# A change to a kernel

A Trainium2 kernel in raw Bass. Each change is traced through the code before it is run; then its result is given, and at the end why.

## The inputs

From the reference program:

~~~python
kernel_name = 'mk_xattn_ffn_d2_seqx_r8_806e46'
~~~

The reference program's inputs, by name, type and shape:

~~~text
x: float32 [4, 256, 256]
itok_BxS_13_99985: int32 [4, 256]
ctx_2048: float32 [4, 256, 256]
mask_BxS2_bk0: bool [4, 256]
L0_ffn_gate_w: float32 [32, 256]
L0_ffn_w11: float32 [32, 128, 256]
L0_ffn_w33: float32 [32, 128, 256]
L0_ffn_w22: float32 [32, 256, 128]
L0_ffn_sw1: float32 [256, 256]
L0_ffn_sw2: float32 [256, 256]
L0_ffn_sw3: float32 [256, 256]
L1_ffn_router_w: float32 [256, 8]
L1_ffn_gate_up_w: float32 [8, 256, 256]
L1_ffn_down_w: float32 [8, 128, 256]
L1_ffn_shared_gate_w: float32 [256, 128]
L1_ffn_shared_up_w: float32 [256, 128]
L1_ffn_shared_down_w: float32 [128, 256]
~~~

## The kernel

This version passes the check below. Parts that the changes do not touch are left out, as marked.

~~~python
from contextlib import ExitStack
import concourse.bass as bass
from concourse import mybir
P = 128
F32 = mybir.dt.float32
F32R = mybir.dt.float32r
I32 = mybir.dt.int32
U32 = mybir.dt.uint32
U8 = mybir.dt.uint8
ALU = mybir.AluOpType
ACT = mybir.ActivationFunctionType
AX_X = mybir.AxisListType.X
EPS = 1e-5
VOCAB = 12500
ROUTE_SCALE = 2.5
GROUPS, TOP_GROUPS, TOP_K0, TOP_K1 = 8, 4, 6, 2
MASKED = 1e30
def block_kernel(nc, x_in, tok_in, ctx_in, ctxT_in, mask_in, gate0_in, w0_in, gate1_in, w1_in, out):
    B, S, D = x_in.shape
    T = B * S
    NT = T // P
    HW = T // 2
    TH = NT // 2
    NP = NT // 2
    C = D // P
    NEX, M = ctx_in.shape[:2]
    FC = M // P
    NA = NEX * FC
    U = [w0_in.shape[0], w1_in.shape[0]]
    E = [gate0_in.shape[2], gate1_in.shape[2]]
    SH = [U[0] - E[0], U[1] - E[1]]
    BK = [1, 3]
    GU = 4 * P
    WC = GU + D
# ... lines 35 to 39 left out
    with ExitStack() as stack:
        def sb(name, shape, dt=F32):
            return stack.enter_context(nc.sbuf_tensor(name, shape, dt))
        def sem(name):
            return stack.enter_context(nc.semaphore(name))
        ps = stack.enter_context(nc.psum_tensor("ps", [P, 8, HW], F32))
# ... lines 46 to 49 left out
        def y_bank(c, h):
            return ps[:, 4 + 2 * c + h, :]
# ... lines 52 to 55 left out
        hT = sb("hT", [P, C, T])
# ... lines 57 to 69 left out
        ctxT_hi = sb("ctxT_hi", [P, NEX, C, M], F32R)
        ctxT_lo = sb("ctxT_lo", [P, NEX, C, M], F32R)
# ... lines 72 to 76 left out
        w_hi = sb("w_hi", [P, 2, WC], F32R)
        w_lo = sb("w_lo", [P, 2, WC], F32R)
# ... lines 79 to 83 left out
        act_hi = sb("act_hi", [P, 2, 2, HW], F32R)
        act_lo = sb("act_lo", [P, 2, 2, HW], F32R)
        gate = [sb(f"gate{l}", [P, C, E[l]]) for l in range(2)]
        iota_i = sb("iota_i", [P, E[0]], I32)
        iota_f = sb("iota_f", [P, E[0]])
        scores = sb("scores", [P, NT, E[0]])
        gmax = sb("gmax", [P, NT, GROUPS])
        top_v = sb("top_v", [P, NT, 8])
        top_i = sb("top_i", [P, NT, 8], U32)
        top_f = sb("top_f", [P, NT, 8])
        g_eq = sb("g_eq", [P, NT, GROUPS, TOP_GROUPS])
        g_in = sb("g_in", [P, NT, GROUPS])
        s_in = sb("s_in", [P, NT, E[0]])
        s_cand = sb("s_cand", [P, NT, E[0]])
        w_sum = sb("w_sum", [P, NT])
        w_rec = sb("w_rec", [P, NT])
        at_least = sb("at_least", [P, NT, E[0]])
        tied = sb("tied", [P, NT, E[0]])
        behind = sb("behind", [P, NT, E[0]])
        ctok = [sb(f"ctok{l}", [P, NT, 32]) for l in range(2)]
        ctrn = [sb(f"ctrn{l}", [P, NT, 32]) for l in range(2)]
# ... lines 105 to 120 left out
        ctxT_loaded = [sem(f"ctxT_loaded{e}") for e in range(NEX)]
        ctx_loaded, tok_loaded = sem("ctx_loaded"), sem("tok_loaded")
        mask_loaded, gates_loaded = sem("mask_loaded"), sem("gates_loaded")
        ident_ready, iota_ready, mask_ready = sem("ident_ready"), sem("iota_ready"), sem("mask_ready")
# ... lines 125 to 138 left out
        lo_done = [sem(f"hT_lo_done{k}") for k in range(4)]
        hT_done = [sem(f"hT_done{k}") for k in range(4)]
# ... lines 141 to 144 left out
        act_done = [sem(f"act_done{j}") for j in range(3)]
        act_hi_done = [sem(f"act_hi_done{j}") for j in range(3)]
        act_lo_done = [sem(f"act_lo_done{j}") for j in range(3)]
        down_done = [sem(f"down_done{j}") for j in range(3)]
# ... lines 149 to 152 left out
        wgu_lo = [sem(f"wgu_lo{l}") for l in range(2)]
        wdn_hi = [sem(f"wdn_hi{l}") for l in range(2)]
        wdn_lo = [sem(f"wdn_lo{l}") for l in range(2)]
# ... lines 156 to 162 stand in the diff
        e_done, eT_done, eT_copied, pv_done = sem("e_done"), sem("eT_done"), sem("eT_copied"), sem("pv_done")
        rec_done, escale_done = sem("rec_done"), sem("escale_done")
        stored = sem("stored")
        x_v = x_in.rearrange("b s d -> (b s) d").rearrange("(t p) d -> p t d", p=P)
        out_v = out.rearrange("b s d -> (b s) d").rearrange("(t p) d -> p t d", p=P)
        UNIT_FIRST = [(0, 0), (0, 1), (1, 0), (1, 1)]
# ... lines 169 to 177 stand in the diff
            def load_x(p):
                sp.dma_start(x[:, 2 * p:2 * p + 2, :], x_v[:, 2 * p:2 * p + 2, :]).then_inc(x_loaded[p], 16)
            def load_ctxT(e):
                sp.dma_start(ctxT_sb[:, e, :, :], ctxT_in[e].rearrange("(c p) m -> p c m", p=P))\
                  .then_inc(ctxT_loaded[e], 16)
            def load_w(l, n, s):
                sp.dma_start(w_raw[:, s, :], W[l][n, :, :]).then_inc(w_loaded[l][s], 16)
            def load_w_again(l, n, s):
                sp.wait_ge(wgu_lo[l], n - 1)
                sp.wait_ge(wdn_lo[l], n - 1)
                load_w(l, n, s)
            def load_c_row(l, n, s):
                rows = cT_dram[l].rearrange("(q e) x -> e q x", q=4)
                sp.dma_start(coef[:, s, :, :], rows[n - SH[l], :, :].partition_broadcast(P))\
                  .then_inc(c_loaded[l][s], 16)
            def load_c(l, n, s):
# ... lines 194 to 200 stand in the diff
            load_x(1)
            load_ctxT(0)
            load_x(2)
            load_x(3)
            sp.dma_start(tok[:, :], tok_in.partition_broadcast(P)).then_inc(tok_loaded, 16)
            for e in range(1, NEX):
# ... lines 207 to 209 left out
            sp.dma_start(gate[0][:, :, :], gate0_in).then_inc(gates_loaded, 16)
            sp.dma_start(gate[1][:, :, :], gate1_in).then_inc(gates_loaded, 16)
            sp.dma_start(ctx_sb[:, :, :, :], ctx_in.rearrange("b (c p) d -> p b c d", p=P)).then_inc(ctx_loaded, 16)
            sp.dma_start(mask_w[:, :, :], mask_in.partition_broadcast(P)).then_inc(mask_loaded, 16)
# ... lines 214 to 222 left out
            sp.wait_ge(wgu_lo[0], U[0])
            sp.wait_ge(wdn_lo[0], U[0])
# ... lines 225 to 228 left out
            sp.wait_ge(act_done[1], 2 * U[0])
# ... lines 230 to 235 left out
            for p in range(NP):
                sp.wait_ge(x_new[4], p + 1)
                sp.dma_start(out_v[:, 2 * p:2 * p + 2, :], x[:, 2 * p:2 * p + 2, :]).then_inc(stored, 16)
            sp.wait_ge(stored, 16 * NP)
        @block.gpsimd
        def _(pool):
# ... lines 242 to 244 left out
            pool.affine_select(out=ident[:, :], in_=ident[:, :], compare_op=ALU.not_equal, fill=1.0,
                               base=0, pattern=[[-1, P]], channel_multiplier=1).then_inc(ident_ready, 1)
            pool.iota(iota_i[:, :], pattern=[[1, E[0]]], base=0, channel_multiplier=0).then_inc(iota_ready, 1)
            pool.wait_ge(neghalf_ready, 1)
            def inverse_std(k, p):
                r = slice(2 * p, 2 * p + 2)
                pool.wait_ge(mv_done[k], 2 * p + 2)
                pool.tensor_scalar(veps[:, r], meanvar[:, r, 1], EPS, None, ALU.add).then_inc(ve_done[k], 1)
                pool.wait_ge(ve_done[k], p + 1)
                pool.tensor_tensor(rstd[:, r], veps[:, r], neghalf[:, :], ALU.pow).then_inc(rs_done[k], 1)
                pool.wait_ge(rs_done[k], p + 1)
# ... lines 256 to 289 stand in the diff
                            inverse_std(k, p)
        @block.scalar
        def _(a):
            def round_gate_up(l, q, s, reuse=True):
                a.wait_ge(w_loaded[l][s], 16 * q + 16)
                if reuse:
                    a.wait_ge(gu_done[l + 1], 4 * q + 2 * s - 2)
                a.activation(w_hi[:, s, 0:GU], w_raw[:, s, 0:GU], ACT.Copy).then_inc(wgu_hi[l], 1)
            def round_down(l, q, s, reuse=True):
# ... lines 299 to 306 stand in the diff
                t = 2 * p + 1
                a.wait_ge(sh_done[k], p + 1)
                a.activation(hn[:, t, :], x[:, t, :], ACT.Identity, bias=shift[:, t:t + 1],
                             scale=rstd[:, t:t + 1]).then_inc(h_odd[k], 1)
            def turned_hi(k, h):
                a.wait_ge(h_turned[k], h + 1)
                for c in range(C):
                    a.activation(hT_hi[:, c, half(h)], y_bank(c, h), ACT.Copy).then_inc(hi_done[k], 1)
            def turned_whole(k, h):
                a.wait_ge(h_turned[k], h + 1)
                for c in range(C):
# ... lines 318 to 323 stand in the diff
            def silu(j, g, b, src, fresh=False):
                if not fresh:
                    a.wait_ge(act_done[j], g - 1)
                a.activation(sil[:, b, :], src, ACT.Silu).then_inc(sil_done[j], 1)
            def silu_gate(j, g, b, fresh=False):
                a.wait_ge(gate_done[j], g + 1)
                silu(j, g, b, gate_bank(b), fresh)
# ... lines 331 to 333 left out
            def round_act(j, g, b, n, s, h, reuse=True):
                a.wait_ge(act_done[j], g + 1)
                if reuse:
                    a.wait_ge(down_done[j], 2 * n + h - 3)
                a.activation(act_hi[:, s, h, :], act[:, b, :], ACT.Copy).then_inc(act_hi_done[j], 1)
            def step(l, q, s):
# ... lines 340 to 342 left out
                for h in range(2):
                    if l == 1:
                        silu_gated(2 * n + h, h)
                    else:
                        silu_gate(1, 2 * n + h, h)
                for h in range(2):
                    round_act(l + 1, 2 * n + h, h, n, s, h)
            def tail(l):
                j, k, N = l + 1, BK[l] + 1, U[l]
                g0 = 2 * N - 4
                round_gate_up(l, (N - 1) // 2, (N - 1) % 2)
                round_down(l, (N - 2) // 2, N % 2)
                groups = last_groups(N)
                for first in (0, 2):
                    for g, n, h in groups[first:first + 2]:
                        if l == 1:
                            silu_gated(g, g % 2)
                        else:
# ... lines 361 to 367 stand in the diff
                                norm_odd(k, 0)
                    if first == 0:
                        for g, n, h in groups[0:2]:
                            round_act(j, g, g % 2, n, n % 2, h)
                        round_down(l, (N - 1) // 2, (N - 1) % 2)
# ... lines 373 to 379 stand in the diff
            a.wait_ge(neghalf_ready, 1)
            a.activation(warm[:, :], neghalf[:, :], ACT.Silu)
            norm_odd(0, 0)
            round_ctxT(0)
# ... lines 384 to 386 left out
            norm_odd(0, 3)
            turned_hi(0, 1)
# ... lines 389 to 428 stand in the diff
                    step(0, q, s)
            tail(0)
            for i in range(NT + 2):
# ... lines 432 to 438 left out
                if i >= 1 and i - 1 < NT:
                    t = i - 1
                    a.wait_ge(eT_done, t + 1)
                    a.activation(exT[:, t, :, :], ps[:, 2 + t % 2, 0:M].rearrange("p (c q) -> p c q", c=FC),
                                 ACT.Copy).then_inc(eT_copied, 1)
# ... lines 444 to 456 left out
            a.wait_ge(logits_done[1], 1)
            a.activation(scores[:, :, 0:E[1]], y_bank(1, 0)[:, 0:NT * E[1]].rearrange("p (t e) -> p t e", e=E[1]),
                         ACT.Copy).then_inc(scores_done[1], 1)
            round_act(2, 0, 0, 0, 0, 0, False)
            a.wait_ge(route[1], NT)
            a.activation(probs[:, :, :], top_v[:, :, 0:TOP_K1], ACT.Sigmoid).then_inc(probs_done, 1)
# ... lines 463 to 476 left out
        def _(v):
# ... lines 478 to 498 left out
            def turned_lo(k, h):
                for c in range(C):
                    v.wait_ge(hi_done[k], 2 * h + c + 1)
                    v.tensor_tensor(hT_lo[:, c, half(h)], y_bank(c, h) if k == 0 else hT[:, c, half(h)],
                                    hT_hi[:, c, half(h)].bitcast(F32),
                                    ALU.subtract).then_inc(lo_done[k], 1)
            def rest_gate_up(l, n, s):
                v.wait_ge(wgu_hi[l], n + 1)
                v.tensor_tensor(w_lo[:, s, 0:GU], w_raw[:, s, 0:GU], w_hi[:, s, 0:GU].bitcast(F32),
                                ALU.subtract).then_inc(wgu_lo[l], 1)
            def rest_down(l, n, s):
                v.wait_ge(wdn_hi[l], n + 1)
                v.tensor_tensor(w_lo[:, s, GU:WC], w_raw[:, s, GU:WC], w_hi[:, s, GU:WC].bitcast(F32),
                                ALU.subtract).then_inc(wdn_lo[l], 1)
            def plain(j, g, b, fresh=False):
                v.wait_ge(sil_done[j], g + 1)
                v.wait_ge(gu_done[j], g + 1)
                if not fresh:
                    v.wait_ge(act_lo_done[j], g - 1)
                v.tensor_tensor(act[:, b, :], sil[:, b, :], up_bank(b), ALU.mult).then_inc(act_done[j], 1)
# ... lines 519 to 536 left out
            def routed(l, groups):
# ... lines 538 to 559 left out
            def tail(l):
                k, N = BK[l] + 1, U[l]
# ... lines 562 to 574 left out
            def rest_ctxT(e):
                v.wait_ge(ctx_hi_done, e + 1)
                v.tensor_tensor(ctxT_lo[:, e, :, :], ctxT_sb[:, e, :, :], ctxT_hi[:, e, :, :].bitcast(F32),
                                ALU.subtract).then_inc(ctx_lo_done, 1)
# ... lines 579 to 585 left out
            turned_lo(0, 0)
# ... lines 587 to 589 left out
            for h in range(2):
                v.tensor_scalar(ge1[:, half(h)], tok[:, half(h)], float(PER_EXPERT), None, ALU.is_ge)\
                 .then_inc(ge_done, 1)
                if h == 1:
                    turned_lo(0, 1)
                v.wait_ge(ge_done, 3 * h + 1)
                v.scalar_tensor_tensor(ge2[:, half(h)], tok[:, half(h)], float(2 * PER_EXPERT), ge1[:, half(h)],
                                       ALU.is_ge, ALU.add).then_inc(ge_done, 1)
                v.wait_ge(ge_done, 3 * h + 2)
# ... lines 599 to 702 stand in the diff
            v.tensor_scalar(mask_big[:, :, :], mask_f[:, :, :], -1.0, -MASKED, ALU.add, ALU.mult).then_inc(mask_ready, 1)
            v.tensor_reduce(valid[:, :], mask_f[:, :, :], AX_X, ALU.max).then_inc(mask_ready, 1)
            v.wait_ge(mask_ready, 3)
            with v.Fori(1, U[0] // 2 - 1) as q:
# ... lines 707 to 711 left out
            for i in range(NT + 4):
                if i < NT:
                    b = i // 2
                    v.wait_ge(s_done, i + 1)
                    v.scalar_tensor_tensor(sc1[:, i, :], ps[:, i % 2, 0:M], -float(D) ** -0.5, mask_f[:, b, :],
                                           ALU.mult, ALU.mult).then_inc(sc1_done, 1)
# ... lines 718 to 761 left out
            four = [P, NT, E[1], TOP_K1]
# ... lines 763 to 787 left out
        def _(pe):
            def split_product(dst, w_h, w_l, m_h, m_l, start, stop):
                pe.matmul(dst, w_h, m_h, start=start, stop=False)
                pe.matmul(dst, w_h, m_l, start=False, stop=False)
                return pe.matmul(dst, w_l, m_h, start=False, stop=stop)
            def turn_sums(k, h):
                pe.wait_ge(y_evac[k], 2 * h + 2)
                for t in range(TH * h, TH * h + TH):
                    p = t // 2
                    for c in range(C):
                        at = D * (t % 2) + P * c
                        mm = pe.transpose(y_bank(p % 2, h)[:, at:at + P], yT[:, c, P * t:P * t + P], ident[:, :])
                    if t % 2 == 1:
                        mm.then_inc(y_turned[k], 1)
            def turn_norm(k, h):
                if k in (1, 2):
                    pe.wait_ge(x_new[k], 2 * h + 2)
                elif k == 3:
                    pe.wait_ge(x_new[3], TH * h + TH)
                for t in range(TH * h, TH * h + TH):
                    if t % 2 == 0:
                        pe.wait_ge(h_even[k], t // 2 + 1)
                    else:
                        pe.wait_ge(h_odd[k], t // 2 + 1)
                    for c in range(C):
# ... lines 813 to 824 stand in the diff
                                           hT_lo[:, c, half(h)], c == 0, c == C - 1)
                    if o == 0:
                        mm.then_inc(gate_done[l + 1], 1)
                mm.then_inc(gu_done[l + 1], 1)
            def unit_up(l, n, s, before="routed"):
                pe.wait_ge(wgu_lo[l], n + 1)
                for h in range(2):
                    gate_up(l, 2 * n + h, h, s, h, before)
            def down(j, g, s, h, w_h, w_l, first=False, last=False):
                pe.wait_ge(act_lo_done[j], g + 1)
                for c in range(C):
                    w = slice(P * c, P * c + P)
# ... lines 837 to 846 stand in the diff
                groups = last_groups(N)
                def up(i):
                    g, n, h = groups[i]
                    gate_up(l, g, g % 2, n % 2, h)
                def down_last(i):
                    g, n, h = groups[i]
                    s = n % 2
                    down(j, g, s, h, w_hi[:, s, GU:WC], w_lo[:, s, GU:WC], last=(n == N - 1))
                pe.wait_ge(wgu_lo[l], N)
                up(0)
                up(1)
                unit_down(l, N - 3, (N - 3) % 2)
                up(2)
                pe.wait_ge(wdn_lo[l], N - 1)
                down_last(0)
                pe.wait_ge(wdn_lo[l], N)
                down_last(1)
                up(3)
                turn_sums(k, 0)
                down_last(2)
                if k < 4:
# ... lines 868 to 888 stand in the diff
                for c in range(C):
                    w = slice(P * f, P * f + P)
# ... lines 891 to 939 stand in the diff
                for s in range(2):
                    unit_up(0, 2 * q + s, s)
                    unit_down(0, 2 * q - 1 + s, 1 - s)
            tail(0)
            pe.wait_ge(ctx_loaded, 16)
            def score(t):
                pe.wait_ge(hT_done[2], 2 * (t // TH) + 2)
                if t >= 2:
                    pe.wait_ge(sc1_done, t - 1)
                for c in range(C):
                    mm = pe.matmul(ps[:, t % 2, 0:M], hT[:, c, P * t:P * t + P], ctxT_sb[:, t // 2, c, :],
                                   start=(c == 0), stop=(c == C - 1))
                mm.then_inc(s_done, 1)
            def turn_exp(t):
# ... lines 954 to 956 left out
                for c in range(FC):
                    mm = pe.transpose(ps[:, 2 + t % 2, P * c:P * c + P], ex[:, t, P * c:P * c + P], ident[:, :])
                mm.then_inc(eT_done, 1)
            def readout(t):
                pe.wait_ge(eT_copied, t + 1)
                if t % TH == 0:
                    pe.wait_ge(hT_done[2], 2 * (t // TH) + 2)
                if t % TH >= 2:
                    pe.wait_ge(x_new[3], t - 1)
                for c in range(FC):
                    mm = pe.matmul(y_bank(t % 2, t // TH)[:, 0:D], exT[:, t, c, :], ctx_sb[:, t // 2, c, :],
                                   start=(c == 0), stop=(c == FC - 1))
                mm.then_inc(pv_done, 1)
            score(0)
            score(1)
            for t in range(2, NT + 3):
# ... lines 973 to 976 left out
                if t == 2:
                    turn_norm(2, 1)
                if t >= 3:
                    readout(t - 3)
                if t == NT:
                    turn_norm(3, 0)
            pe.wait_ge(wgu_lo[1], 1)
# ... lines 984 to 993 stand in the diff
            with pe.Fori(1, (U[1] - 2) // 2) as q:
                for s in range(2):
                    unit_up(1, 2 * q + s, s)
                    unit_down(1, 2 * q - 1 + s, 1 - s)
            unit_up(1, U[1] - 3, 0)
            unit_down(1, U[1] - 4, 1)
            tail(1)
def kernel(x, itok_BxS_13_99985, ctx_2048, mask_BxS2_bk0, L0_ffn_gate_w, L0_ffn_w11, L0_ffn_w33, L0_ffn_w22,
# ... lines 1002 to 1009 left out
    def units(gate, up, down):
# ... lines 1011 to 1049 left out
~~~

## The check

Each version is built for the chip and then run in the instruction-level simulator with its race detector on. The run must end, and the outputs must be finite and agree with the reference within bounds. A version can fail by a data race, a semaphore race, a deadlock, NaN or inf, wrong values, a read of memory that it has not written, or a refusal by the build. The simulator fills memory that was never written with NaN and refuses most reads of bytes that still belong to an earlier tile. The race detector takes semaphore waits and drains, with what follows from them, as order. Queue order serves between TensorE's matmuls and transposes, except in the row-tile case below; on another engine it does not order a compute instruction's write after an earlier compute instruction's read, whatever the distance. It also counts as data races, when nothing orders them, two engines on one PSUM bank and 32-partition quadrant, reads included; two matmuls from different row tiles of one tiling mode into one bank and quadrant; and two Pool instructions in which different Q7 cores both read or both write the same 16 partitions, the cores being counted from each operand's start partition. A wait on an engine's compute instruction covers its earlier compute instructions. Most reads of SBUF or PSUM bytes last written under another tensor's name are refused, padding included.

## Change 1, to the kernel above

~~~diff
--- before.py
+++ after.py
@@ -156,7 +156,7 @@
         logits_done = [sem(f"logits_done{l}") for l in range(2)]
         scores_done = [sem(f"scores_done{l}") for l in range(2)]
         route = [sem(f"route_step{l}") for l in range(2)]
-        probs_done = sem("probs_done")
+        probs_done, iota_done = sem("probs_done"), sem("iota_f_done")
         ctrn_done = [sem(f"ctrn_done{l}") for l in range(2)]
         c_stored = [sem(f"c_stored{l}") for l in range(2)]
         s_done, sc1_done, sc2_done = sem("s_done"), sem("sc1_done"), sem("sc2_done")
@@ -169,9 +169,6 @@
         HALF_FIRST = [(0, 0), (1, 0), (0, 1), (1, 1)]
         def last_groups(n_units):
             return [(2 * n_units - 4 + i, n_units - 2 + u, h) for i, (u, h) in enumerate(HALF_FIRST)]
-        a_groups = [(i, u, h) for i, (u, h) in enumerate(HALF_FIRST)]
-        a_groups += [(2 * n + h, n, h) for n in range(2, NA - 2) for h in range(2)]
-        a_groups += last_groups(NA)
         block = stack.enter_context(nc.Block())
         @block.sync
         def _(sp):
@@ -194,7 +191,7 @@
                 sp.wait_ge(act_done[l + 1], 2 * n - 2)
                 load_c_row(l, n, s)
             def store_c(l):
-                sp.wait_ge(ctrn_done[l], 1)
+                sp.wait_ge(ctrn_done[l], 2 - l)
                 sp.dma_start(cT_dram[l], ctrn[l][:, :, :].rearrange("p t j -> p (t j)")).then_inc(c_stored[l], 16)
                 sp.wait_ge(c_stored[l], 16)
             load_x(0)
@@ -256,34 +253,42 @@
                 t = 2 * p + 1
                 pool.tensor_scalar(shift[:, t:t + 1], meanvar[:, t, 0:1], rstd[:, t:t + 1], -1.0,
                                    ALU.mult, ALU.mult).then_inc(sh_done[k], 1)
-            def split_act(j, g, b, n, s, h, reuse):
+            def split_act(j, g, b, s, h, read):
                 pool.wait_ge(act_hi_done[j], g + 1)
-                if reuse:
-                    pool.wait_ge(down_done[j], 2 * n + h - 3)
+                if read is not None:
+                    pool.wait_ge(down_done[j], read)
                 pool.tensor_tensor(act_lo[:, s, h, :], act[:, b, :], act_hi[:, s, h, :].bitcast(F32),
                                    ALU.subtract).then_inc(act_lo_done[j], 1)
+            def split_a(g):
+                split_act(0, g, g % 2, g % 2, g // NA, g - 1 if g % NA >= 2 else None)
             for p in range(NP):
                 inverse_std(0, p)
-            for g, n, h in a_groups[:-1]:
-                split_act(0, g, g % 2, n, n % 2, h, n >= 2)
+            for g in range(NA + 5):
+                split_a(g)
             inverse_std(1, 0)
             inverse_std(1, 1)
-            split_act(0, 2 * NA - 1, 1, NA - 1, 1, 1, True)
+            for g in range(NA + 5, 2 * NA):
+                split_a(g)
             inverse_std(1, 2)
+            split_act(1, 0, 0, 0, 0, None)
             inverse_std(1, 3)
+            split_act(1, 1, 1, 1, 0, None)
+            split_act(1, 2, 0, 0, 1, None)
+            split_act(1, 3, 1, 1, 1, None)
             for l in range(2):
                 j = l + 1
-                for g, (n, h) in enumerate(UNIT_FIRST if l else HALF_FIRST):
-                    split_act(j, g, g % 2, n, n, h, False)
+                if l == 1:
+                    for g, (n, h) in enumerate(UNIT_FIRST):
+                        split_act(j, g, h, n, h, None)
                 with pool.Fori(1, (U[l] - 2) // 2) as q:
                     for s in range(2):
                         for h in range(2):
-                            split_act(j, 4 * q + 2 * s + h, h, 2 * q + s, s, h, True)
+                            split_act(j, 4 * q + 2 * s + h, h, s, h, 4 * q + 2 * s + h - 3)
                 if l == 1:
-                    split_act(j, 2 * U[l] - 6, 0, U[l] - 3, 0, 0, True)
-                    split_act(j, 2 * U[l] - 5, 1, U[l] - 3, 0, 1, True)
+                    split_act(j, 2 * U[l] - 6, 0, 0, 0, 2 * U[l] - 9)
+                    split_act(j, 2 * U[l] - 5, 1, 0, 1, 2 * U[l] - 8)
                 for g, n, h in last_groups(U[l]):
-                    split_act(j, g, g % 2, n, n % 2, h, True)
+                    split_act(j, g, g % 2, n % 2, h, 2 * n + h - 3)
                 if l == 0:
                     for k in (2, 3):
                         for p in range(NP):
@@ -299,8 +304,8 @@
                 if reuse:
                     a.wait_ge(down_done[l + 1], 4 * q + 2 * s - 2)
                 a.activation(w_hi[:, s, GU:WC], w_raw[:, s, GU:WC], ACT.Copy).then_inc(wdn_hi[l], 1)
-            def evac_y(k, j, units, h):
-                a.wait_ge(down_done[j], 2 * units - 2 + 2 * h)
+            def evac_y(k, j, downs, h):
+                a.wait_ge(down_done[j], downs)
                 for c in range(C):
                     a.activation(yT[:, c, half(h)], y_bank(c, h), ACT.Copy).then_inc(y_evac[k], 1)
             def norm_odd(k, p):
@@ -318,6 +323,8 @@
                     a.activation(hT[:, c, half(h)], y_bank(c, h), ACT.Copy).then_inc(hT_done[k], 1)
             def turned_both(k, h):
                 turned_whole(k, h)
+                rounded(k, h)
+            def rounded(k, h):
                 for c in range(C):
                     a.wait_ge(hT_done[k], 2 * h + c + 1)
                     a.activation(hT_hi[:, c, half(h)], hT[:, c, half(h)], ACT.Copy).then_inc(hi_done[k], 1)
@@ -361,7 +368,7 @@
                             silu_gate(j, g, g % 2)
                         if g == g0 + 2:
                             round_act(j, g, 0, n, n % 2, h)
-                            evac_y(k, j, N, 0)
+                            evac_y(k, j, 2 * N - 2, 0)
                         elif g == g0 + 3:
                             round_act(j, g, 1, n, n % 2, h)
                             if k < 4:
@@ -373,7 +380,7 @@
                 if k < 4:
                     norm_odd(k, 1)
                     turned_whole(k, 0)
-                evac_y(k, j, N, 1)
+                evac_y(k, j, 2 * N, 1)
             def round_ctxT(e):
                 a.wait_ge(ctxT_loaded[e], 16)
                 a.activation(ctxT_hi[:, e, :, :], ctxT_sb[:, e, :, :], ACT.Copy).then_inc(ctx_hi_done, 1)
@@ -389,40 +396,56 @@
             def silu_a(g):
                 a.wait_ge(gu_done[0], g + 1)
                 silu(0, g, g % 2, ps[:, g % 4, :], fresh=(g < 2))
-            for g in range(0, 2 * NA - 2, 2):
+            def round_a(g):
+                a.wait_ge(act_done[0], g + 1)
+                if g % NA >= 2:
+                    a.wait_ge(down_done[0], g - 1)
+                a.activation(act_hi[:, g % 2, g // NA, :], act[:, g % 2, :], ACT.Copy).then_inc(act_hi_done[0], 1)
+            def sigmoid_scores(h):
+                a.wait_ge(logits_done[0], h + 1)
+                a.activation(scores[:, TH * h:TH * h + TH, :],
+                             y_bank(1, h)[:, 0:TH * E[0]].rearrange("p (t e) -> p t e", e=E[0]),
+                             ACT.Sigmoid).then_inc(scores_done[0], 1)
+            for g in range(NA + 4):
                 silu_a(g)
-                silu_a(g + 1)
-                if g % 4 == 0 and g // 4 + 1 < NEX:
-                    round_ctxT(g // 4 + 1)
-                for i, n, h in a_groups[g:g + 2]:
-                    round_act(0, i, i % 2, n, n % 2, h, n >= 2)
-            round_gate_up(0, 0, 0, False)
-            round_down(0, 0, 0, False)
-            round_gate_up(0, 0, 1, False)
-            silu_a(2 * NA - 2)
-            silu_a(2 * NA - 1)
+                if g % 2 == 0 and g // 2 + 1 < NEX:
+                    round_ctxT(g // 2 + 1)
+                if g >= 1:
+                    round_a(g - 1)
+                if g == 6:
+                    round_gate_up(0, 0, 0, False)
+                    round_down(0, 0, 0, False)
+                if g == 8:
+                    round_gate_up(0, 0, 1, False)
+                    round_down(0, 0, 1, False)
+            round_a(NA + 3)
             evac_y(1, 0, NA, 0)
-            round_act(0, 2 * NA - 2, 0, NA - 2, 0, 1)
-            round_act(0, 2 * NA - 1, 1, NA - 1, 1, 1)
+            silu_a(NA + 4)
+            round_a(NA + 4)
+            silu_a(NA + 5)
+            round_a(NA + 5)
             norm_odd(1, 0)
             norm_odd(1, 1)
-            evac_y(1, 0, NA, 1)
-            turned_both(1, 0)
+            silu_a(NA + 6)
+            turned_whole(1, 0)
+            round_a(NA + 6)
+            rounded(1, 0)
+            silu_a(NA + 7)
+            round_a(NA + 7)
+            sigmoid_scores(0)
+            evac_y(1, 0, 2 * NA, 1)
+            silu_gate(1, 0, 0, fresh=True)
+            round_act(1, 0, 0, 0, 0, 0, False)
             norm_odd(1, 2)
+            silu_gate(1, 1, 1, fresh=True)
             norm_odd(1, 3)
+            round_act(1, 1, 1, 1, 1, 0, False)
             turned_both(1, 1)
-            silu_gate(1, 0, 0, fresh=True)
-            silu_gate(1, 1, 1, fresh=True)
-            a.wait_ge(logits_done[0], 1)
-            a.activation(scores[:, :, :], y_bank(1, 0)[:, 0:NT * E[0]].rearrange("p (t e) -> p t e", e=E[0]),
-                         ACT.Sigmoid).then_inc(scores_done[0], 1)
-            round_act(1, 0, 0, 0, 0, 0, False)
-            round_act(1, 1, 1, 1, 1, 0, False)
+            sigmoid_scores(1)
             silu_gate(1, 2, 0)
+            round_act(1, 2, 0, 0, 0, 1, False)
             silu_gate(1, 3, 1)
             round_gate_up(0, 1, 0)
-            round_down(0, 0, 1, False)
-            round_act(1, 2, 0, 0, 0, 1, False)
             round_act(1, 3, 1, 1, 1, 1, False)
             with a.Fori(1, U[0] // 2 - 1) as q:
                 for s in range(2):
@@ -599,104 +622,126 @@
                 v.scalar_tensor_tensor(eid[:, half(h)], tok[:, half(h)], float(3 * PER_EXPERT), ge2[:, half(h)],
                                        ALU.is_ge, ALU.add).then_inc(ge_done, 1)
             v.wait_ge(ge_done, 6)
-            def masked(g, n, h):
-                b = g % 2
+            def masked(g):
+                b, n, h = g % 2, g % NA, g // NA
                 times_up(0, g, b, ps[:, g % 4, :])
-                if g % 4 == 1 and g // 4 + 1 < NEX:
-                    rest_ctxT(g // 4 + 1)
                 v.wait_ge(prod_done[0], g + 1)
                 if g >= 2:
                     v.wait_ge(act_lo_done[0], g - 1)
                 v.scalar_tensor_tensor(act[:, b, :], eid[:, half(h)], float(n // FC), prod[:, b, :],
                                        ALU.is_equal, ALU.mult).then_inc(act_done[0], 1)
-            for g, n, h in a_groups[:-2]:
-                masked(g, n, h)
-            rest_gate_up(0, 0, 0)
-            rest_down(0, 0, 0)
-            rest_gate_up(0, 1, 1)
-            masked(*a_groups[-2])
-            masked(*a_groups[-1])
+            STEPS = 8 + 4 * TH + 9
+            K = TOP_K0 - 1
+            three = [P, TH, E[0]]
+            def route_groups(h):
+                r, at = slice(TH * h, TH * h + TH), STEPS * h
+                v.wait_ge(scores_done[0], h + 1)
+                v.tensor_reduce(gmax[:, r, :], scores[:, r, :].rearrange("p t (g j) -> p t g j", g=GROUPS), AX_X,
+                                ALU.max).then_inc(route[0], 1)
+                v.wait_ge(route[0], at + 1)
+                for t in range(TH):
+                    v.max(top_v[:, TH * h + t, :], gmax[:, TH * h + t, :]).then_inc(route[0], 1)
+                for t in range(TH):
+                    v.wait_ge(route[0], at + 2 + t)
+                    v.max_index(top_i[:, TH * h + t, :], top_v[:, TH * h + t, :],
+                                gmax[:, TH * h + t, :]).then_inc(route[0], 1)
+                at += 1 + 2 * TH
+                v.wait_ge(route[0], at)
+                v.tensor_copy(top_f[:, r, :], top_i[:, r, :]).then_inc(route[0], 1)
+                v.wait_ge(route[0], at + 1)
+                four = [P, TH, GROUPS, TOP_GROUPS]
+                v.tensor_tensor(g_eq[:, r, :, :],
+                                iota_f[:, 0:GROUPS].unsqueeze(1).unsqueeze(3).to_broadcast(four),
+                                top_f[:, r, 0:TOP_GROUPS].unsqueeze(2).to_broadcast(four),
+                                ALU.is_equal).then_inc(route[0], 1)
+                v.wait_ge(route[0], at + 2)
+                v.tensor_reduce(g_in[:, r, :], g_eq[:, r, :, :], AX_X, ALU.add).then_inc(route[0], 1)
+                v.wait_ge(route[0], at + 3)
+                four = [P, TH, GROUPS, E[0] // GROUPS]
+                sc_v, si_v, ca_v = (a[:, r, :].rearrange("p t (g j) -> p t g j", g=GROUPS)
+                                    for a in (scores, s_in, s_cand))
+                v.tensor_tensor(si_v, sc_v, g_in[:, r, :].unsqueeze(3).to_broadcast(four),
+                                ALU.mult).then_inc(route[0], 1)
+                v.tensor_scalar(gmax[:, r, :], g_in[:, r, :], -1.0, None, ALU.add).then_inc(route[0], 1)
+                v.wait_ge(route[0], at + 5)
+                v.tensor_tensor(ca_v, si_v, gmax[:, r, :].unsqueeze(3).to_broadcast(four),
+                                ALU.add).then_inc(route[0], 1)
+            def route_experts(h):
+                r, at = slice(TH * h, TH * h + TH), STEPS * h + 2 * TH + 7
+                v.wait_ge(route[0], at)
+                for t in range(TH):
+                    v.max(top_v[:, TH * h + t, :], s_cand[:, TH * h + t, :]).then_inc(route[0], 1)
+                for t in range(TH):
+                    v.wait_ge(route[0], at + 1 + t)
+                    v.max_index(top_i[:, TH * h + t, :], top_v[:, TH * h + t, :],
+                                s_cand[:, TH * h + t, :]).then_inc(route[0], 1)
+                v.tensor_reduce(w_sum[:, r], top_v[:, r, 0:TOP_K0], AX_X, ALU.add).then_inc(route[0], 1)
+                v.tensor_tensor(at_least[:, r, :], s_cand[:, r, :], top_v[:, r, K:K + 1].to_broadcast(three),
+                                ALU.is_ge).then_inc(route[0], 1)
+                v.tensor_tensor(tied[:, r, :], s_cand[:, r, :], top_v[:, r, K:K + 1].to_broadcast(three),
+                                ALU.is_equal).then_inc(route[0], 1)
+            def route_weights(h):
+                r, at = slice(TH * h, TH * h + TH), STEPS * h + 4 * TH + 7
+                v.wait_ge(route[0], at + 1)
+                v.reciprocal(w_rec[:, r], w_sum[:, r]).then_inc(route[0], 1)
+                v.tensor_copy(top_f[:, r, :], top_i[:, r, :]).then_inc(route[0], 1)
+                v.wait_ge(route[0], at + 5)
+                v.tensor_tensor(behind[:, r, :], iota_f[:, :].unsqueeze(1).to_broadcast(three),
+                                top_f[:, r, K:K + 1].to_broadcast(three), ALU.is_gt).then_inc(route[0], 1)
+                v.scalar_tensor_tensor(s_in[:, r, :], scores[:, r, :], ROUTE_SCALE,
+                                       w_rec[:, r].unsqueeze(2).to_broadcast(three), ALU.mult, ALU.mult)\
+                 .then_inc(route[0], 1)
+                v.wait_ge(route[0], at + 7)
+                v.tensor_tensor(tied[:, r, :], tied[:, r, :], behind[:, r, :], ALU.mult).then_inc(route[0], 1)
+                v.wait_ge(route[0], at + 8)
+                v.tensor_tensor(at_least[:, r, :], at_least[:, r, :], tied[:, r, :],
+                                ALU.subtract).then_inc(route[0], 1)
+                v.wait_ge(route[0], at + 9)
+                v.tensor_tensor(ctok[0][:, r, :], at_least[:, r, :], s_in[:, r, :], ALU.mult).then_inc(route[0], 1)
+                v.wait_ge(route[0], at + 10)
+                v.transpose(ctrn[0][:, r, :].rearrange("p t e -> p (t e)"),
+                            ctok[0][:, r, :].rearrange("p t e -> p (t e)")).then_inc(ctrn_done[0], 1)
+            v.wait_ge(iota_ready, 1)
+            v.tensor_copy(iota_f[:, :], iota_i[:, :]).then_inc(iota_done, 1)
+            for g in range(NA + 5):
+                masked(g)
+                if g % 2 == 0 and g // 2 + 1 < NEX:
+                    rest_ctxT(g // 2 + 1)
+                if g == 7:
+                    rest_gate_up(0, 0, 0)
+                    rest_down(0, 0, 0)
+                if g == 9:
+                    rest_gate_up(0, 1, 1)
+                    rest_down(0, 1, 1)
             add_pair(1, 0)
             moments(1, 0)
             add_pair(1, 1)
             moments(1, 1)
+            masked(NA + 5)
             norm_even(1, 0)
             norm_even(1, 1)
+            masked(NA + 6)
+            turned_lo(1, 0)
+            masked(NA + 7)
+            v.wait_ge(iota_done, 1)
+            route_groups(0)
             add_pair(1, 2)
             moments(1, 2)
-            turned_lo(1, 0)
             add_pair(1, 3)
             moments(1, 3)
+            plain(1, 0, 0, fresh=True)
             norm_even(1, 2)
             norm_even(1, 3)
+            plain(1, 1, 1, fresh=True)
+            route_experts(0)
             turned_lo(1, 1)
-            plain(1, 0, 0, fresh=True)
-            plain(1, 1, 1, fresh=True)
-            v.wait_ge(iota_ready, 1)
-            v.tensor_copy(iota_f[:, :], iota_i[:, :]).then_inc(route[0], 1)
-            v.wait_ge(scores_done[0], 1)
-            v.tensor_reduce(gmax[:, :, :], scores[:, :, :].rearrange("p t (g j) -> p t g j", g=GROUPS), AX_X,
-                            ALU.max).then_inc(route[0], 1)
-            v.wait_ge(route[0], 2)
-            for t in range(NT):
-                v.max(top_v[:, t, :], gmax[:, t, :]).then_inc(route[0], 1)
-            for t in range(NT):
-                v.wait_ge(route[0], 3 + t)
-                v.max_index(top_i[:, t, :], top_v[:, t, :], gmax[:, t, :]).then_inc(route[0], 1)
-            v.wait_ge(route[0], 18)
-            v.tensor_copy(top_f[:, :, :], top_i[:, :, :]).then_inc(route[0], 1)
-            v.wait_ge(route[0], 19)
-            four = [P, NT, GROUPS, TOP_GROUPS]
-            v.tensor_tensor(g_eq[:, :, :, :],
-                            iota_f[:, 0:GROUPS].unsqueeze(1).unsqueeze(3).to_broadcast(four),
-                            top_f[:, :, 0:TOP_GROUPS].unsqueeze(2).to_broadcast(four),
-                            ALU.is_equal).then_inc(route[0], 1)
-            v.wait_ge(route[0], 20)
-            v.tensor_reduce(g_in[:, :, :], g_eq[:, :, :, :], AX_X, ALU.add).then_inc(route[0], 1)
-            v.wait_ge(route[0], 21)
-            four = [P, NT, GROUPS, E[0] // GROUPS]
-            sc_v = scores[:, :, :].rearrange("p t (g j) -> p t g j", g=GROUPS)
-            si_v = s_in[:, :, :].rearrange("p t (g j) -> p t g j", g=GROUPS)
-            ca_v = s_cand[:, :, :].rearrange("p t (g j) -> p t g j", g=GROUPS)
-            v.tensor_tensor(si_v, sc_v, g_in[:, :, :].unsqueeze(3).to_broadcast(four), ALU.mult).then_inc(route[0], 1)
-            v.tensor_scalar(gmax[:, :, :], g_in[:, :, :], -1.0, None, ALU.add).then_inc(route[0], 1)
-            v.wait_ge(route[0], 23)
-            v.tensor_tensor(ca_v, si_v, gmax[:, :, :].unsqueeze(3).to_broadcast(four), ALU.add).then_inc(route[0], 1)
+            route_weights(0)
+            route_groups(1)
             plain(1, 2, 0)
+            route_experts(1)
+            plain(1, 3, 1)
+            route_weights(1)
             rest_gate_up(0, 2, 0)
-            v.wait_ge(route[0], 24)
-            for t in range(NT):
-                v.max(top_v[:, t, :], s_cand[:, t, :]).then_inc(route[0], 1)
-            for t in range(NT):
-                v.wait_ge(route[0], 25 + t)
-                v.max_index(top_i[:, t, :], top_v[:, t, :], s_cand[:, t, :]).then_inc(route[0], 1)
-            three = [P, NT, E[0]]
-            K = TOP_K0 - 1
-            v.tensor_reduce(w_sum[:, :], top_v[:, :, 0:TOP_K0], AX_X, ALU.add).then_inc(route[0], 1)
-            v.tensor_tensor(at_least[:, :, :], s_cand[:, :, :], top_v[:, :, K:K + 1].to_broadcast(three),
-                            ALU.is_ge).then_inc(route[0], 1)
-            v.tensor_tensor(tied[:, :, :], s_cand[:, :, :], top_v[:, :, K:K + 1].to_broadcast(three),
-                            ALU.is_equal).then_inc(route[0], 1)
-            v.wait_ge(route[0], 41)
-            v.reciprocal(w_rec[:, :], w_sum[:, :]).then_inc(route[0], 1)
-            v.tensor_copy(top_f[:, :, :], top_i[:, :, :]).then_inc(route[0], 1)
-            v.wait_ge(route[0], 45)
-            v.tensor_tensor(behind[:, :, :], iota_f[:, :].unsqueeze(1).to_broadcast(three),
-                            top_f[:, :, K:K + 1].to_broadcast(three), ALU.is_gt).then_inc(route[0], 1)
-            v.scalar_tensor_tensor(s_in[:, :, :], scores[:, :, :], ROUTE_SCALE,
-                                   w_rec[:, :].unsqueeze(2).to_broadcast(three), ALU.mult, ALU.mult)\
-             .then_inc(route[0], 1)
-            v.wait_ge(route[0], 47)
-            v.tensor_tensor(tied[:, :, :], tied[:, :, :], behind[:, :, :], ALU.mult).then_inc(route[0], 1)
-            v.wait_ge(route[0], 48)
-            v.tensor_tensor(at_least[:, :, :], at_least[:, :, :], tied[:, :, :], ALU.subtract).then_inc(route[0], 1)
-            v.wait_ge(route[0], 49)
-            v.tensor_tensor(ctok[0][:, :, :], at_least[:, :, :], s_in[:, :, :], ALU.mult).then_inc(route[0], 1)
-            v.wait_ge(route[0], 50)
-            v.transpose(ctrn[0][:, :, :].rearrange("p t e -> p (t e)"),
-                        ctok[0][:, :, :].rearrange("p t e -> p (t e)")).then_inc(ctrn_done[0], 1)
-            plain(1, 3, 1)
-            rest_down(0, 1, 1)
             v.wait_ge(mask_loaded, 16)
             v.tensor_copy(mask_f[:, :, :], mask_w[:, :, :].bitcast(U8)).then_inc(mask_ready, 1)
             v.wait_ge(mask_ready, 1)
@@ -813,12 +858,14 @@
                         mm = pe.transpose(y_bank(c, h)[:, P * (t % TH):P * (t % TH) + P],
                                           hn[:, t, P * c:P * c + P], ident[:, :])
                 mm.then_inc(h_turned[k], 1)
-            def gate_up(l, g, b, s, h, before="routed"):
+            def gate_up(l, g, b, s, h, before="routed", between=None):
                 if before == "routed":
                     pe.wait_ge(prod_done[l + 1], g - 1 - 2 * SH[l])
                 elif before == "shared":
                     pe.wait_ge(act_done[l + 1], g - 1)
                 for o, dst in ((0, gate_bank(b)), (2 * P, up_bank(b))):
+                    if o and between:
+                        between()
                     for c in range(C):
                         w = slice(o + P * c, o + P * c + P)
                         mm = split_product(dst, w_hi[:, s, w], w_lo[:, s, w], hT_hi[:, c, half(h)],
@@ -837,10 +884,10 @@
                     mm = split_product(y_bank(c, h), w_h[:, w], w_l[:, w], act_hi[:, s, h, :], act_lo[:, s, h, :],
                                        first, last)
                 mm.then_inc(down_done[j], 1)
-            def unit_down(l, n, s, groups=None, first=False):
+            def unit_down(l, n, s, first=False):
                 pe.wait_ge(wdn_lo[l], n + 1)
                 for h in range(2):
-                    down(l + 1, 2 * n + h if groups is None else groups.index((n, h)), s, h,
+                    down(l + 1, 2 * n + h, s, h,
                          w_hi[:, s, GU:WC], w_lo[:, s, GU:WC], first)
             def tail(l):
                 j, k, N = l + 1, BK[l] + 1, U[l]
@@ -868,21 +915,28 @@
                     turn_norm(k, 0)
                 down_last(3)
                 turn_sums(k, 1)
-            def logits(l, h):
-                pe.wait_ge(hT_done[BK[l]], 2 * h + 2)
+            def logits(h):
+                pe.wait_ge(hT_done[1], 2 * h + 2)
+                for t in range(TH):
+                    for c in range(C):
+                        at = HW * h + P * t
+                        mm = pe.matmul(y_bank(1, h)[:, E[0] * t:E[0] * t + E[0]], hT[:, c, at:at + P],
+                                       gate[0][:, c, :], start=(c == 0), stop=(c == C - 1))
+                mm.then_inc(logits_done[0], 1)
+            def logits1(h):
+                pe.wait_ge(hT_done[3], 2 * h + 2)
                 for t in range(TH * h, TH * h + TH):
                     for c in range(C):
-                        mm = pe.matmul(y_bank(1, 0)[:, E[l] * t:E[l] * t + E[l]], hT[:, c, P * t:P * t + P],
-                                       gate[l][:, c, :], start=(c == 0), stop=(c == C - 1))
+                        mm = pe.matmul(y_bank(1, 0)[:, E[1] * t:E[1] * t + E[1]], hT[:, c, P * t:P * t + P],
+                                       gate[1][:, c, :], start=(c == 0), stop=(c == C - 1))
                 if h == 1:
-                    mm.then_inc(logits_done[l], 1)
-            pe.wait_ge(ident_ready, 1)
-            turn_norm(0, 0)
-            def hidden(g, n, h):
+                    mm.then_inc(logits_done[1], 1)
+            def hidden(g):
+                n, h = g % NA, g // NA
                 e, f = n // FC, n % FC
-                if f == 0:
+                if h == 0 and f == 0:
                     pe.wait_ge(ctx_lo_done, e + 1)
-                if g < 4:
+                if n == 0:
                     pe.wait_ge(lo_done[0], 2 * h + 2)
                 if g >= 4:
                     pe.wait_ge(prod_done[0], g - 3)
@@ -891,49 +945,49 @@
                     mm = split_product(ps[:, g % 4, :], ctxT_hi[:, e, c, w], ctxT_lo[:, e, c, w],
                                        hT_hi[:, c, half(h)], hT_lo[:, c, half(h)], c == 0, c == C - 1)
                 mm.then_inc(gu_done[0], 1)
-            def down_a(n, h):
-                g = [i for i, u, w in a_groups if (u, w) == (n, h)][0]
+            def down_a(g):
+                n, h = g % NA, g // NA
                 e, f = n // FC, n % FC
                 down(0, g, n % 2, h, ctxT_hi[:, e, f, :], ctxT_lo[:, e, f, :], n == 0, n == NA - 1)
-            hidden(0, 0, 0)
-            hidden(1, 1, 0)
+            def down_0(g, n, h):
+                pe.wait_ge(wdn_lo[0], n + 1)
+                if n == 0:
+                    pe.wait_ge(scores_done[0], h + 1)
+                down(1, g, n, h, w_hi[:, n, GU:WC], w_lo[:, n, GU:WC], n == 0)
+            pe.wait_ge(ident_ready, 1)
+            turn_norm(0, 0)
+            hidden(0)
+            hidden(1)
             turn_norm(0, 1)
-            hidden(2, 0, 1)
-            hidden(3, 1, 1)
-            for n in range(2, NA - 2):
-                for h in range(2):
-                    hidden(2 * n + h, n, h)
-                for h in range(2):
-                    down_a(n - 2, h)
-            hidden(*a_groups[-4])
-            hidden(*a_groups[-3])
-            for n in (NA - 4, NA - 3):
-                for h in range(2):
-                    down_a(n, h)
-            hidden(*a_groups[-2])
-            down_a(NA - 2, 0)
-            down_a(NA - 1, 0)
-            hidden(*a_groups[-1])
-            turn_sums(1, 0)
-            down_a(NA - 2, 1)
-            down_a(NA - 1, 1)
-            turn_sums(1, 1)
-            turn_norm(1, 0)
+            hidden(2)
+            hidden(3)
+            for g in range(2 * NA):
+                if g + 4 < 2 * NA:
+                    hidden(g + 4)
+                if g == NA:
+                    turn_sums(1, 0)
+                if g == NA + 3:
+                    turn_norm(1, 0)
+                down_a(g)
+            pe.wait_ge(gates_loaded, 32)
+            logits(0)
+            pe.wait_ge(wgu_lo[0], 1)
+            pe.wait_ge(lo_done[1], 2)
+            gate_up(0, 0, 0, 0, 0, before=None, between=lambda: turn_sums(1, 1))
             pe.wait_ge(wgu_lo[0], 2)
-            pe.wait_ge(gates_loaded, 32)
-            pe.wait_ge(lo_done[1], 2)
-            gate_up(0, 0, 0, 0, 0, before=None)
-            logits(0, 0)
+            gate_up(0, 1, 1, 1, 0, before=None)
+            down_0(0, 0, 0)
             turn_norm(1, 1)
-            gate_up(0, 1, 1, 1, 0, before=None)
-            logits(0, 1)
+            down_0(1, 1, 0)
+            logits(1)
             pe.wait_ge(lo_done[1], 4)
             gate_up(0, 2, 0, 0, 1, "shared")
             gate_up(0, 3, 1, 1, 1, "shared")
-            pe.wait_ge(scores_done[0], 1)
-            unit_down(0, 0, 0, HALF_FIRST, first=True)
-            unit_up(0, 2, 0, "shared")
-            unit_down(0, 1, 1, HALF_FIRST)
+            down_0(2, 0, 1)
+            pe.wait_ge(wgu_lo[0], 3)
+            gate_up(0, 4, 0, 0, 0, "shared")
+            down_0(3, 1, 1)
+            gate_up(0, 5, 1, 0, 1, "shared")
             unit_up(0, 3, 1)
             unit_down(0, 2, 0)
             with pe.Fori(2, U[0] // 2 - 1) as q:
@@ -984,10 +1038,10 @@
             pe.wait_ge(lo_done[3], 2)
             gate_up(1, 0, 0, 0, 0, before=None)
             turn_norm(3, 1)
-            logits(1, 0)
+            logits1(0)
             pe.wait_ge(lo_done[3], 4)
             gate_up(1, 1, 1, 0, 1, before=None)
-            logits(1, 1)
+            logits1(1)
             unit_up(1, 1, 1, "shared")
             pe.wait_ge(scores_done[1], 1)
             unit_down(1, 0, 0, first=True)
~~~

### Trace

1. Hunks in order.
 - Semaphores: `iota_done` is added.
 - `a_groups` is deleted; phase A is now indexed by g alone, with n = g % NA and h = g // NA.
 - `store_c` waits for 2 - l on `ctrn_done[l]`.
 - Pool: `split_act` takes an explicit `read` count; `split_a` is new; the layer 0 first four splits are interleaved with `inverse_std`.
 - Scalar: `evac_y` takes a `downs` count; `rounded` is split off `turned_both`; `round_a` and `sigmoid_scores(h)` are new; phase A is reordered with `evac_y(1, 0, NA, 0)` in the middle.
 - Vector: `masked(g)`, routing cut into halves (`STEPS`), and a new interleave.
 - TensorE: `between` in `gate_up`, `logits` per half into `y_bank(1, h)`, `hidden(g)`, `down_a(g)`, `down_0`, and a loop that puts `turn_sums(1, 0)` and `turn_norm(1, 0)` between the downs.

2. Sizes. The old routing waits (`3 + t`, then 18) give NT = 8, so TH = 4, HW = 512 and NP = 4. `t // 2` indexes the contexts, so NEX = 4. The old test `g % 4 == 1 and g // 4 + 1 < NEX` spent four groups (two units, two halves) per context, so FC = 2 and NA = 8. The new `g // 2` agrees with FC = 2. Phase A has 16 groups: g = 0..7 on half 0 and g = 8..15 on half 1.

3. `store_c`: does `ctrn_done[0]` reach 2? `route_weights(0)` and `route_weights(1)` each end in one transpose with `.then_inc(ctrn_done[0], 1)`. The wait is 2 for l = 0 and 1 for l = 1. It closes.

4. Routing counts. `route_groups`: 1 + 4 + 4 + 1 + 1 + 1 + 2 + 1 = 15 = 2·TH + 7. `route_experts`: 4 + 4 + 3 = 11, giving 26. `route_weights`: 2 + 2 + 1 + 1 + 1 = 7, giving 33 = 8 + 16 + 9 = `STEPS`. Its waits 24, 28, 30, 31, 32, 33 each cover the operand just before. Overwrites of `gmax`, `top_v`, `top_f` and `s_in` follow waits that cover their earlier readers. Half 1 starts from 33. The counts hold.

5. Phase A, first trips. TensorE runs hidden(0) and hidden(1), `turn_norm(0, 1)`, hidden(2), hidden(3), then g = 0: hidden(4), which needs `prod_done` >= 1, and down_a(0), which needs `act_lo_done` >= 1. Scalar runs silu_a(0), round_ctxT(1), silu_a(1), round_a(0). hidden(2) has n = 2, f = 0, so it waits for `ctx_lo_done` >= 2. That comes from `rest_ctxT(1)`, which follows masked(0) on Vector and round_ctxT(1) on Scalar. Both need only hidden(0), so no cycle stands here.

6. Banks at the start of half 1. Is `y_bank(c, 1)` still being read for `hT_lo` when down_a(8) starts it? hidden(8) has n = 0 and executes `pe.wait_ge(lo_done[0], 2 * h + 2)`, that is 4, in trip g = 4, well before down_a(8). down_a(8) stands behind that wait on TensorE's queue, so the old readers are past.

7. Middle trip, g = 4. hidden(8) wants `prod_done` >= 5. Scalar's round_a(4) waits `act_done` >= 5 and `down_done` >= 3, which is down_a(2). TensorE issued down_a(2) two trips earlier with no turn between, so progress continues. Slot `act_hi[:, g % 2, g // NA, :]` is last read by down_a(g - 2), and the count g - 1 matches exactly.

8. The half boundary on TensorE. Trip g = 7 issues hidden(11) and down_a(7); `down_done[0]` is then 8. Trip g = 8 is hidden(12), `if g == NA: turn_sums(1, 0)`, then down_a(8). `turn_sums` begins with `pe.wait_ge(y_evac[k], 2 * h + 2)`, so TensorE stops until `y_evac[1]` is 2. Until that passes, `down_done[0]` stays at 8.

9. Who raises `y_evac[1]`? `evac_y(1, 0, NA, 0)` on Scalar, whose two copies each do `.then_inc(y_evac[k], 1)`. The other call with k = 1 is `evac_y(1, 0, 2 * NA, 1)`, much later on the same queue. The first stands after the loop `for g in range(NA + 4)` and after `round_a(NA + 3)`.

10. Can Scalar get there? The last loop trips are g = 9: silu_a(9), round_a(8); g = 10: silu_a(10), round_a(9); g = 11: silu_a(11), round_a(10). round_a(8) and round_a(9) have g % 8 equal to 0 and 1, so they take no `down_done` wait. round_a(10) has 10 % 8 = 2, so `a.wait_ge(down_done[0], g - 1)` asks for 9. The ninth increment is from down_a(8). round_a(11) would then ask for 10.

11. The cycle: TensorE sits in `turn_sums(1, 0)`, before down_a(8), for `y_evac[1]` >= 2. Scalar sits in round_a(10), before `evac_y`, for `down_done[0]` >= 9. Can anything else add to `down_done[0]`? Its only increment is in `down`, and phase A's `down_a` is the only printed caller with j = 0. The Trainium skill's PSUM page calls the ScalarE queue strict FIFO and has MATMULs start and complete in program order, so `evac_y` does not overtake round_a(10) and down_a(8) does not overtake the transposes.

12. Does the cycle depend on the inferred NA? For any NA > 2, the loop's last trip runs round_a(NA + 2), whose remainder is 2 and whose wait is NA + 1, while down_a(NA) stands behind `turn_sums(1, 0)`. The finding is the same.

13. Do the other engines merely stall? Pool's `split_a(10)` waits `act_hi_done` >= 11, the output of round_a(10); Vector's masked(12) needs silu_a(12), which comes after `evac_y`. Neither feeds `y_evac` or `down_done`. They are starved, not a way out.

14. Remaining places, briefly. `down_0` waits `scores_done[0]` >= h + 1 before it restarts `y_bank(1, h)`, which covers the logits reader. `rest_down(0, 1, 1)` at g = 9 has its rounding at Scalar's g = 8 trip. Neither fails before the boundary. Act slots in the first half are protected: `masked` waits `act_lo_done` >= g - 1 before it rewrites `act[:, b]`, and `split_act` in turn follows `act_hi_done`. No race shows up ahead of the cycle in the printed lines.

15. Weighing. The wait cycle between Scalar's round_a(10) and TensorE's `turn_sums(1, 0)` holds on every schedule, and is met before routing on the new order. The lines left out define banks and helpers but place nothing in either of the two printed instruction sequences around the boundary. The forecast is a hang at the start of half 1 of the first stage.

Verdict before the run: it deadlocks (chance of passing: 3 in 100).

### Result

The version deadlocked.

~~~text
DeadlockException: Deadlock detected!
simulate(): machine quiescent with 42 timeline(s) still parked — deadlock:
  core 0 I-1148: parked on SemWait { wait: SyncWait { sync_type: semaphore, id: 186, ant_name: Some("sil_done0"), wait_mode: sem_ge_imm, wait_value: Some(13), wait_reg: None }, receive_overhead_ns: 7 }
  core 0 I-2021: parked on SemWait { wait: SyncWait { sync_type: semaphore, id: 122, ant_name: Some("y_evac1"), wait_mode: sem_ge_imm, wait_value: Some(2), wait_reg: None }, receive_overhead_ns: 29 }
~~~

## Trying a fix

Steps 8 to 11 found it: `y_evac1` stays below 2, starving `sil_done0` of 13. The slip repeats: `turn_norm(1, 0)` precedes `down_a(11)`, though `norm_odd(1, 0)` follows `round_a(13)`, wanting 12 downs. Also, unit 0's down weights are last read by layer 0's third down; `round_down` counts two.

~~~diff
--- before.py
+++ after.py
@@ -448,4 +448,5 @@
             round_gate_up(0, 1, 0)
             round_act(1, 3, 1, 1, 1, 1, False)
+            a.wait_ge(down_done[1], 3)
             with a.Fori(1, U[0] // 2 - 1) as q:
                 for s in range(2):
@@ -965,7 +966,7 @@
                 if g + 4 < 2 * NA:
                     hidden(g + 4)
-                if g == NA:
+                if g == NA + 2:
                     turn_sums(1, 0)
-                if g == NA + 3:
+                if g == NA + 4:
                     turn_norm(1, 0)
                 down_a(g)
~~~

`down_a(9)` now precedes the first turn, releasing `round_a(11)` and `evac_y`; `down_a(11)` precedes the second, releasing `round_a(13)` and `norm_odd`. Both turns still overlap half 1. The added wait needs `down_0(2, 0, 1)`, whose activation and scores Scalar has already supplied, so it closes no cycle. It guards a rounding that likely stands in the left-out lines of `step`. Bank reuse around layer 0's first gate product, and other left-out counts, remain the risk. Chance of passing: 80 in 100.

The patched version passed the check.

The run confirms that the patched version passes; no chip ran it. Moving the turns cures both wait cycles. `turn_sums(1, 0)` now follows two more downs and `turn_norm(1, 0)` one more, so some of the planned earliness is given up, but both stay inside half 1. The wait for 3 rests on a guess at the left-out `round_down` call in `step`. No hunk ran alone, so no run shows the second cycle or that race by itself; the second cycle is read from the printed lines.

## Why change 1 failed

The deciding rule is that a wait is met only by increments whose producers do not stand behind the waiter. It comes from the code's semaphores together with the skill's in-order queues for ScalarE and MATMULs. Before the change, `evac_y(1, 0, NA, 0)` stood ahead of the last two `round_act` calls, and `turn_norm(1, 0)` followed all of phase A's downs.

A second cycle stood behind the first. `norm_odd(1, 0)` is queued after `round_a(13)`, which needs `down_a(11)`, while TensorE put `turn_norm(1, 0)` before that down.

The rule for the added wait is that a count protects a slot if it reaches the slot's last reader; a shorter count is safe only where something else, such as another wait or a drain, already orders that reader before the write. Before, `unit_down` finished unit 0 in two downs; the change makes its second down the third, so `round_down` for unit 2 was likely short by one (not run). A chip would hang on the first cycle likewise (not run).

The trace in hindsight. Step 10's two waits, set against the 8 downs of step 8, decided the case, and step 11 closed the loop. Step 5's "need only hidden(0)" is too narrow: `turned_hi(0, 1)` stands ahead of `silu_a(0)` on Scalar, so `turn_norm(0, 1)` is needed too; TensorE issues it before hidden(2), so no cycle follows. Step 2 derived NA = 8 from counts, and step 12 freed the finding from it. The trace stopped at the first cycle and did not look at `turn_norm(1, 0)` in trip g = 11, where the same slip recurs. Step 14 passed over one place behind the hang: `down_0(2, 0, 1)` is now the third increment of `down_done[1]`, while `round_down` for unit 2 waits only for 4 + 0 - 2 = 2. The call in `step` is left out, so a race there is likely, not run; the patched version adds a wait for 3.

To carry over. When work on one queue is moved behind a hand-off between two engines, count every wait, slot-reuse waits included, issued before the hand-off against the increments the other engine can give before it blocks on that hand-off, and repeat the count for each later hand-off.
